# A change to a kernel

A Trainium2 kernel in Tile for eight cores. Each change is traced through the code before it is run; then its result is given, and at the end why.

## The reference

~~~python
import numpy as np
import jax
import jax.numpy as jnp
def _softmax(x, axis=-1):
    return jax.nn.softmax(x, axis=axis)
def _gelu(x):
    return jax.nn.gelu(x, approximate=True)
def _silu(x):
    return jax.nn.silu(x)
def _sigmoid(x):
    return jax.nn.sigmoid(x)
def _layernorm(x, axis=-1, eps=1e-05):
    m = jnp.mean(x, axis=axis, keepdims=True)
    v = jnp.var(x, axis=axis, keepdims=True)
    return (x - m) / jnp.sqrt(v + eps)
def _scatter_add(tgt, idx, src, axis=0):
    return tgt.at[idx].add(src)
def _segment_sum(src, seg, n):
    return jax.ops.segment_sum(src, seg, n)
kernel_name = 'mk_macaron_d1_jaxref_r4_6227c6'
def setup_float32(seed: int=0):
    np.random.seed(seed)
    _w = jnp.asarray
    def _L0_attn_setup():
        import jax, jax.numpy as jnp
        import numpy as np
        LAMBDA_0 = 1.0
        EPS = 1e-06
        key = jax.random.key(0)
        ks = jax.random.split(key, 5)
        B, T, D, H = (4, 512, 256, 128)
        x = jax.random.normal(ks[0], (B, T, D), dtype=jnp.float32)
        Wq = jax.random.normal(ks[1], (H, D), dtype=jnp.float32) * D ** (-0.5)
        Wk = jax.random.normal(ks[2], (H, D), dtype=jnp.float32) * D ** (-0.5)
        Wv = jax.random.normal(ks[3], (H, D), dtype=jnp.float32) * D ** (-0.5)
        Wo = jax.random.normal(ks[4], (D, H), dtype=jnp.float32) * H ** (-0.5)
        bq = jnp.zeros((H,), jnp.float32)
        bk = jnp.zeros((H,), jnp.float32)
        bv = jnp.zeros((H,), jnp.float32)
        bo = jnp.zeros((D,), jnp.float32)
        return {'x': x, 'Wq': Wq, 'bq': bq, 'Wk': Wk, 'bk': bk, 'Wv': Wv, 'bv': bv, 'Wo': Wo, 'bo': bo}
    _L0_attn_in = _L0_attn_setup()
    def _L0_ffn_setup():
        import jax, jax.numpy as jnp
        import numpy as np
        EMB = 256
        FF = 4 * EMB
        def _ternary(w):
            scale = jnp.maximum(jnp.mean(jnp.abs(w)), 1e-08)
            w_t = jnp.clip(jnp.round(w / scale), -1.0, 1.0)
            return w + jax.lax.stop_gradient(w_t - w)
        key = jax.random.key(0)
        kx, k1, k2, kb1, kb2 = jax.random.split(key, 5)
        x = jax.random.normal(kx, (4, 512, EMB), dtype=jnp.float32)
        lim1 = 1.0 / np.sqrt(EMB)
        lim2 = 1.0 / np.sqrt(FF)
        W1 = jax.random.uniform(k1, (FF, EMB), jnp.float32, -lim1, lim1)
        b1 = jax.random.uniform(kb1, (FF,), jnp.float32, -lim1, lim1)
        W2 = jax.random.uniform(k2, (EMB, FF), jnp.float32, -lim2, lim2)
        b2 = jax.random.uniform(kb2, (EMB,), jnp.float32, -lim2, lim2)
        return {'x': x, 'W1': W1, 'b1': b1, 'W2': W2, 'b2': b2}
    _L0_ffn_in = _L0_ffn_setup()
    _d = {'L0_attn_x': _L0_attn_in['x'], 'L0_attn_Wq': _L0_attn_in['Wq'], 'L0_attn_bq': _L0_attn_in['bq'], 'L0_attn_Wk': _L0_attn_in['Wk'], 'L0_attn_bk': _L0_attn_in['bk'], 'L0_attn_Wv': _L0_attn_in['Wv'], 'L0_attn_bv': _L0_attn_in['bv'], 'L0_attn_Wo': _L0_attn_in['Wo'], 'L0_attn_bo': _L0_attn_in['bo'], 'L0_ffn_W1': _L0_ffn_in['W1'], 'L0_ffn_b1': _L0_ffn_in['b1'], 'L0_ffn_W2': _L0_ffn_in['W2'], 'L0_ffn_b2': _L0_ffn_in['b2']}
    _x0 = _d['L0_attn_x']
    _d['L0_attn_x'] = jax.random.normal(jax.random.fold_in(jax.random.key(0), 1), (8, 1024, 256), dtype=_x0.dtype)
    del _x0
    return _d
def reference_float32(L0_attn_x, L0_attn_Wq, L0_attn_bq, L0_attn_Wk, L0_attn_bk, L0_attn_Wv, L0_attn_bv, L0_attn_Wo, L0_attn_bo, L0_ffn_W1, L0_ffn_b1, L0_ffn_W2, L0_ffn_b2):
    def _L0_attn_ref(x, Wq, bq, Wk, bk, Wv, bv, Wo, bo):
        import jax, jax.numpy as jnp
        import numpy as np
        LAMBDA_0 = 1.0
        EPS = 1e-06
        B, T, D = x.shape
        H = Wq.shape[0]
        Q = jnp.einsum('btd,hd->bth', x, Wq) + bq
        K = jnp.einsum('btd,hd->bth', x, Wk) + bk
        V = jnp.einsum('btd,hd->bth', x, Wv) + bv
        A0 = jnp.broadcast_to(jnp.eye(H, dtype=jnp.float32) / LAMBDA_0, (B, H, H))
        M0 = jnp.zeros((B, H, H), jnp.float32)
        def step(carry, qkv):
            A, M = carry
            q, k, v = qkv
            s_t = jnp.sum(k * q, axis=-1, keepdims=True)
            u = k / (jnp.linalg.norm(k, axis=-1, keepdims=True) + EPS)
            Au = jnp.einsum('bij,bj->bi', A, u)
            denom = 1.0 + jnp.sum(u * Au, axis=-1, keepdims=True)
            A = A - jnp.einsum('bi,bj->bij', Au, Au) / denom[..., None]
            z = Au / denom
            alpha = s_t * z
            M = M + jnp.einsum('bi,bj->bij', v, alpha)
            o = jnp.einsum('bij,bj->bi', M, q)
            return ((A, M), o)
        qkv = (jnp.swapaxes(Q, 0, 1), jnp.swapaxes(K, 0, 1), jnp.swapaxes(V, 0, 1))
        _, O = jax.lax.scan(step, (A0, M0), qkv)
        O = jnp.swapaxes(O, 0, 1)
        return jnp.einsum('bth,dh->btd', O, Wo) + bo
    def _L0_ffn_ref(x, W1, b1, W2, b2):
        import jax, jax.numpy as jnp
        import numpy as np
        EMB = 256
        FF = 4 * EMB
        def _ternary(w):
            scale = jnp.maximum(jnp.mean(jnp.abs(w)), 1e-08)
            w_t = jnp.clip(jnp.round(w / scale), -1.0, 1.0)
            return w + jax.lax.stop_gradient(w_t - w)
        h = jnp.einsum('bsd,fd->bsf', x, _ternary(W1)) + b1
        h = jax.nn.gelu(h, approximate=False)
        out = jnp.einsum('bsf,df->bsd', h, _ternary(W2)) + b2
        return out
    x = L0_attn_x
    x = x + 0.5 * _L0_ffn_ref(_layernorm(x, axis=-1), L0_ffn_W1, L0_ffn_b1, L0_ffn_W2, L0_ffn_b2)
    x = x + _L0_attn_ref(_layernorm(x, axis=-1), L0_attn_Wq, L0_attn_bq, L0_attn_Wk, L0_attn_bk, L0_attn_Wv, L0_attn_bv, L0_attn_Wo, L0_attn_bo)
    x = x + 0.5 * _L0_ffn_ref(_layernorm(x, axis=-1), L0_ffn_W1, L0_ffn_b1, L0_ffn_W2, L0_ffn_b2)
    return x
_drawn_inputs = setup_float32
def setup_float32(seed=0):
    import zlib
    import numpy as np
    out = dict(_drawn_inputs(seed))
    spreads = {'L0_attn_bq': (0.0, 0.1),
     'L0_attn_bk': (0.0, 0.1),
     'L0_attn_bv': (0.0, 0.1),
     'L0_attn_bo': (0.0, 2.0)}
    factors = {'L0_ffn_b1': 8.0, 'L0_ffn_b2': 200.0}
    for name, (base, spread) in spreads.items():
        noise = np.random.default_rng([zlib.crc32(name.encode()), seed]).standard_normal(out[name].shape)
        drawn = base * np.exp(spread * noise) if base else spread * noise
        out[name] = jnp.asarray(drawn.astype(out[name].dtype))
    for name, factor in factors.items():
        out[name] = (out[name] * factor).astype(out[name].dtype)
    return out
def setup_inputs():
    return {k: jnp.asarray(v).astype(jnp.bfloat16) for k, v in setup_float32(0).items()}
def reference(**inputs):
    out = reference_float32(**{k: v.astype(jnp.float32) for k, v in inputs.items()})
    return jax.tree.map(lambda v: v.astype(jnp.bfloat16), out)
~~~

## The kernel

This version passes the check below.

~~~python
from contextlib import nullcontext
import numpy as np
import concourse.bass as bass
import concourse.tile as tile
from concourse import mybir
from concourse.libnrt import PhysicalAddress, get_dma_mask_from_physical, logical_to_physical_core_id
F32, BF16, F16, U16 = mybir.dt.float32, mybir.dt.bfloat16, mybir.dt.float16, mybir.dt.uint16
ALU = mybir.AluOpType
ACTF = mybir.ActivationFunctionType
AX = mybir.AxisListType
P = 128
T = 1024
D = 256
H = 128
FF = 1024
NCH = T // P
LEVELS = (64, 32)
LEAF = 32
REP = 4
ITS_R1 = 7
ITS_LV = 5
N_LEAF = 18
PREFIX_KAPPA = {0: 1 + 3 * P, 1: 1 + 7 * P}
def input_shard_spec():
    return {"L0_attn_x": (("core_a", "core_b", "hbm"), None, None)}
def newton_coeffs(kappa, its):
    l = 1.0 / kappa
    out = []
    for k in range(its):
        c = float(np.float16(1 + l))
        hi = c * c / 4
        lo = min(l * (c - l), c - 1)
        s = 1.0 / hi
        l = lo / hi
        if k == its - 1:
            s *= 2.0 / (1 + l)
        out.append((s, c))
    return out
def richardson_steps(kappa, n):
    th, de = (kappa + 1) / 2, (kappa - 1) / 2
    roots = [th + de * np.cos((2 * i + 1) * np.pi / (2 * n)) for i in range(n)]
    order = [max(roots)]
    roots.remove(order[0])
    while roots:
        nxt = max(roots, key=lambda r: sum(np.log(abs(r - q)) for q in order))
        order.append(nxt)
        roots.remove(nxt)
    return [float(1.0 / r) for r in order]
def level_scale(b):
    return float(np.float16(1.0 / (1 + b)))
def const_tables():
    p = np.arange(P)[:, None]
    f = np.arange(P)[None, :]
    cols = {}
    parts = []
    def add(name, arr):
        arr = np.asarray(arr, np.float32).reshape(P, -1)
        cols[name] = (sum(a.shape[1] for a in parts), arr.shape[1])
        parts.append(arr)
    add("ident", p == f)
    add("flip", p + f == P - 1)
    for b in LEVELS:
        pb, fb = p // b, f // b
        same = pb == fb
        add(f"early{b}", np.stack([same & (pb % 2 == 0), same & (pb % 2 == 1)], 1) * level_scale(b))
        sib = (pb // 2 == fb // 2) & (pb != fb)
        add(f"sib{b}", np.stack([sib & (pb % 2 == 0), sib & (pb % 2 == 1)], 1))
    add("leafdiag", (p // LEAF) == (f // LEAF))
    g = np.arange(LEAF)[None, :]
    add("leafeye", (p % LEAF) == g)
    add("leafmask", np.stack([(p % LEAF) < g, (p % LEAF) > g], 1))
    add("causal", np.stack([p <= f, (P - 1 - p) <= f], 1))
    return np.concatenate(parts, 1), cols
def kernel(tc, ins, outs):
    nc = tc.nc
    PE, V, A, G, SY = nc.tensor, nc.vector, nc.scalar, nc.gpsimd, nc.sync
    x_in = ins["L0_attn_x"]
    out = outs[0]
    table_np, cols = const_tables()
    r1c = {g: newton_coeffs(PREFIX_KAPPA[g], ITS_R1) for g in (0, 1)}
    lvc = {b: newton_coeffs(1 + b, ITS_LV) for b in LEVELS}
    newton = {"neg": -1.0}
    for g in (0, 1):
        newton["x1", g] = r1c[g][0][0] * r1c[g][0][1] / PREFIX_KAPPA[g]
        for k in range(1, ITS_R1):
            newton["r1", g, k] = -r1c[g][k][1]
    for b in LEVELS:
        newton["x0", b] = level_scale(b)
        for k in range(ITS_LV):
            newton["lv", b, k] = -lvc[b][k][1]
    table = nc.inline_tensor(table_np.astype(np.float16), name="tables")
    with (
        tc.sbuf_pool(name="const", bufs=1) as cst,
        tc.sbuf_pool(name="res", bufs=1) as res,
        tc.sbuf_pool(name="work", bufs=2) as wk,
        tc.sbuf_pool(name="small", bufs=4) as sm,
        tc.psum_pool(name="ps", bufs=1) as ps,
    ):
        def behind(ins):
            return nullcontext() if ins is None else tc.issue_after(ins)
        def psum(tag, bufs, shape, dt=F32):
            return ps.tile(shape, dt, tag=tag, bufs=bufs, name=tag)
        turn = [0]
        def ps_up(shape=(P, 512), dt=F32):
            turn[0] ^= 1
            return psum(f"up{turn[0]}", 1, list(shape), dt)
        def ps_dn():
            return psum("dn", 1, [P, 2, D])
        def ps_tr(dt, n=1024):
            return psum("tr", 1, [P, n], dt)
        def ps_at(g, shape, dt=F32):
            return psum(f"at{g}", 2, shape, dt)
        with tc.block(schedule_with_timeline_sim=True):
            x_bf = cst.tile([P, NCH, D], BF16, name="x_bf")
            xv = x_in.rearrange("b (n p) d -> p (b n) d", p=P)
            w1 = cst.tile([P, 8, D], BF16, name="w1")
            w2 = cst.tile([P, 2, FF], BF16, name="w2")
            tab = cst.tile([P, table_np.shape[1]], F16, name="tab")
            SY.dma_start(out=x_bf[:, 0:4, :], in_=xv[:, 0:4, :])
            A.dma_start(out=w1[:], in_=ins["L0_ffn_W1"].rearrange("(j p) d -> p j d", p=P))
            brow = cst.tile([9, P], BF16, name="brow")
            SY.dma_start(out=brow[0:8, :], in_=ins["L0_ffn_b1"].rearrange("(j p) -> j p", p=P))
            SY.dma_start(out=brow[8:9, :], in_=ins["L0_attn_bq"][None, :])
            SY.dma_start(out=w2[:], in_=ins["L0_ffn_W2"].rearrange("(k p) f -> p k f", p=P))
            SY.dma_start(out=x_bf[:, 4:8, :], in_=xv[:, 4:8, :])
            b2o = cst.tile([1, 2 * D], BF16, name="b2o")
            SY.dma_start(out=b2o[:, 0:D], in_=ins["L0_ffn_b2"][None, :])
            SY.dma_start(out=b2o[:, D:2 * D], in_=ins["L0_attn_bo"][None, :])
            SY.dma_start(out=tab[:], in_=table[:])
            wqkv = cst.tile([P, 3, D], BF16, name="wqkv")
            for i, n in enumerate(("Wq", "Wk", "Wv")):
                SY.dma_start(out=wqkv[:, i, :], in_=ins["L0_attn_" + n][:, :])
            wo = cst.tile([P, 2, H], BF16, name="wo")
            SY.dma_start(out=wo[:], in_=ins["L0_attn_Wo"].rearrange("(k p) h -> p k h", p=P))
            bqkv = cst.tile([1, 3 * H], BF16, name="bqkv")
            for i, n in enumerate(("bq", "bk", "bv")):
                SY.dma_start(out=bqkv[:, i * H:(i + 1) * H], in_=ins["L0_attn_" + n][None, :])
            def tb(name):
                o, n = cols[name]
                return tab[:, o:o + n]
            id16 = tb("ident")
            idb = cst.tile([P, P], BF16, name="idb")
            G.memset(idb[:], 1.0)
            G.affine_select(idb[:], idb[:], [[-1, P]], ALU.is_equal, 0.0, base=0, channel_multiplier=1)
            flipb = cst.tile([P, P], BF16, name="flipb")
            G.memset(flipb[:], 1.0)
            G.affine_select(flipb[:], flipb[:], [[1, P]], ALU.is_equal, 0.0, base=-(P - 1), channel_multiplier=1)
            ones_row = cst.tile([1, P], BF16, name="ones_row")
            V.memset(ones_row[:], 1.0)
            ones_sq = cst.tile([P, P], F32, name="ones_sq")
            V.memset(ones_sq[:], 1.0)
            ones_bf = cst.tile([P, P], BF16, name="ones_bf")
            V.memset(ones_bf[:], 1.0)
            expn = cst.tile([P, 4], F32, name="expn")
            V.memset(expn[:], -0.5)
            exph = cst.tile([P, 4], F32, name="exph")
            V.memset(exph[:], 0.5)
            warm = cst.tile([P, 1], F32, name="warm")
            A.activation(warm[:], ones_sq[:, 0:1], ACTF.Gelu)
            keys = list(newton)
            ident_all = cst.tile([P, len(keys), P], F16, name="ident_all")
            scaled_np = np.eye(P)[:, None, :] * np.array([newton[k] for k in keys])[None, :, None]
            SY.dma_start(out=ident_all[:], in_=nc.inline_tensor(scaled_np.astype(np.float16), name="scaled_ident")[:])
            ident_c = {k: ident_all[:, i, :] for i, k in enumerate(keys)}
            def threshold(part, n, nm):
                tot = ps_up()
                PE.matmul(tot[:, 0:2], lhsT=ones_sq[:], rhs=part[:], start=True, stop=True)
                th = sm.tile([P, 2], F32, name=f"th_{nm}")
                V.tensor_reduce(th[:, 1:2], tot[:, 0:2], axis=AX.X, op=ALU.add)
                V.tensor_scalar(th[:, 0:1], th[:, 1:2], 1.0 / n, 1e-8, ALU.mult, ALU.max)
                return th[:, 0:1]
            def ternary(dst, src, th):
                neg = wk.tile([P, dst.shape[1], dst.shape[2]], BF16, name="neg")
                V.tensor_scalar(neg[:], src, -2.0, th, ALU.mult, ALU.is_gt)
                V.tensor_scalar(dst, src, 2.0, th, ALU.mult, ALU.is_gt)
                return V.tensor_tensor(dst, dst, neg[:], ALU.subtract).ins
            def ln_stats(src):
                stats = []
                pool_last = None
                for q in range(2):
                    mv = sm.tile([P, 2, 2], F32, name="mv")
                    for i in range(2):
                        st = sm.tile([P, 6], F32, name="bnst")
                        V.bn_stats(st[:], src[:, 2 * q + i, :])
                        last = V.bn_aggr(mv[:, i, :], st[:])
                    rstd = sm.tile([P, 2], F32, name="rstd")
                    with behind(pool_last):
                        G.tensor_scalar(rstd[:], mv[:, :, 1], 1e-5, 1.0, ALU.add, ALU.mult)
                        pool_last = G.tensor_tensor(rstd[:], rstd[:], expn[:, 0:2], ALU.pow).ins
                    stats.append((mv, rstd))
                return stats, last.ins, pool_last
            def ln_apply(src, stats, dst):
                for q, (mv, rstd) in enumerate(stats):
                    nmr = sm.tile([P, 1], F32, name="nmr")
                    V.scalar_tensor_tensor(nmr[:], mv[:, 1, 0:1], -1.0, rstd[:, 1:2], ALU.mult, ALU.mult)
                    last = V.tensor_scalar(dst[:, 2 * q, :], src[:, 2 * q, :], mv[:, 0, 0:1], rstd[:, 0:1], ALU.subtract, ALU.mult)
                    A.activation(dst[:, 2 * q + 1, :], src[:, 2 * q + 1, :], ACTF.Identity, bias=nmr[:], scale=rstd[:, 1:2])
                return last.ins
            def layernorm(src, dst):
                stats, _, last = ln_stats(src)
                ln_apply(src, stats, dst)
                return last
            def transpose_tokens(src, banks, flip_odd=False):
                dst = wk.tile([P, 2, 512], BF16, name="xnT")
                for k in range(2):
                    pt = banks[k]([P, 512], BF16)
                    for i in range(4):
                        PE.transpose(pt[:, i * P:(i + 1) * P], src[:, i, k * P:(k + 1) * P], flipb[:] if flip_odd and i % 2 else idb[:])
                    (V.tensor_copy if k else A.copy)(dst[:, k, :], pt[:])
                return dst
            bank_tr = lambda sh, dt: psum("tr", 1, sh, dt)
            bank_dn = lambda sh, dt: psum("dn", 1, sh, dt)
            bank_up = ps_up
            bank_up1 = lambda sh, dt: psum("up1", 1, sh, dt)
            bank_up0 = lambda sh, dt: psum("up0", 1, sh, dt)
            bank_at = [lambda sh, dt, g=g: ps_at(g, sh, dt) for g in (0, 1)]
            x1 = res.tile([P, NCH, D], F32, name="x1")
            x2 = x1
            xn0 = wk.tile([P, 4, D], BF16, name="xn")
            st0, last_v, last_g = ln_stats(x_bf[:, 0:4, :])
            w1t = cst.tile([P, 2, FF], BF16, name="w1t")
            pw1 = []
            for q in range(2):
                pt = ps_at(0, [P, 1024], BF16)
                for jj in range(4):
                    j = 4 * q + jj
                    for k in range(2):
                        last_t = PE.transpose(pt[:, k * 512 + jj * P:k * 512 + (jj + 1) * P], w1[:, j, k * P:(k + 1) * P], idb[:]).ins
                pw1.append(pt[:].rearrange("p (k f) -> p k f", k=2))
            part1 = sm.tile([P, 2], F32, name="part_w1")
            scr = wk.tile([P, 8, 512], BF16, name="hT")
            A.activation(scr[:, 0:2, :].rearrange("p a b -> p (a b)"), w1[:, 0:4, :].rearrange("p a b -> p (a b)"), ACTF.Abs, accum_out=part1[:, 0:1])
            with behind(last_v):
                last_v = V.tensor_reduce(part1[:, 1:2], w1[:, 4:8, :], axis=AX.XY, op=ALU.add, apply_absolute_value=True).ins
            with behind(last_v):
                last_v = ln_apply(x_bf[:, 0:4, :], st0, xn0)
            with behind(last_v), behind(last_t):
                th1 = threshold(part1, FF * D, "w1")
                last_v = ternary(w1t[:, :, 0:256], pw1[0][:, :, 0:256], th1)
            xnT0 = transpose_tokens(xn0, (bank_tr, bank_dn))
            absw = wk.tile([P, 8, 512], BF16, name="hT")
            absf = absw[:].rearrange("p a b -> p (a b)")
            w2f = w2[:].rearrange("p a b -> p (a b)")
            for q in range(1, 4):
                if q == 2:
                    with behind(last_v):
                        for h in (slice(0, 1024), slice(1024, 2048)):
                            last_v = V.tensor_scalar(absf[:, h].bitcast(U16), w2f[:, h].bitcast(U16), 0x7FFF, None, ALU.bitwise_and).ins
                with behind(last_v):
                    last_v = ternary(w1t[:, :, q * 256:(q + 1) * 256], pw1[q // 2][:, :, q % 2 * 256:(q % 2 + 1) * 256], th1)
            pt = ps_tr(BF16)
            PE.transpose(pt[:, 0:9], brow[:], idb[0:9, 0:9])
            bcol = cst.tile([P, 9], F32, name="bcol")
            V.tensor_copy(bcol[:], pt[:, 0:9])
            w2t = cst.tile([P, 8, D], BF16, name="w2t")
            def transpose_w2():
                for q in range(2):
                    pt = ps_at(1, [P, 1024], BF16)
                    for jj in range(4):
                        for k in range(2):
                            j = q * 4 + jj
                            PE.transpose(pt[:, (jj * 2 + k) * P:(jj * 2 + k + 1) * P], w2[:, k, j * P:(j + 1) * P], idb[:])
                    A.copy(w2t[:, q * 4:q * 4 + 4, :].rearrange("p a b -> p (a b)"), pt[:])
            def ternary_w2():
                tot = psum("dn", 1, [P, 512])
                for q in range(4):
                    PE.matmul(tot[:], lhsT=ones_bf[:], rhs=absf[:, q * 512:(q + 1) * 512], start=(q == 0), stop=(q == 3))
                th = sm.tile([P, 2], F32, name="th_w2")
                A.activation(absw[:, 0, :], tot[:], ACTF.Copy, accum_out=th[:, 1:2])
                V.tensor_scalar(th[:, 0:1], th[:, 1:2], 1.0 / (FF * D), 1e-8, ALU.mult, ALU.max)
                for q in range(2):
                    w = w2t[:, q * 4:q * 4 + 4, :]
                    ternary(w, w, th[:, 0:1])
            wqkvt = cst.tile([P, 2, 3 * H], BF16, name="wqkvt")
            wot = cst.tile([P, D], BF16, name="wot")
            def late_setup():
                pt = ps_tr(BF16)
                for k in range(2):
                    for i in range(3):
                        PE.transpose(pt[:, (k * 3 + i) * P:(k * 3 + i + 1) * P], wqkv[:, i, k * P:(k + 1) * P], idb[:])
                for k in range(2):
                    PE.transpose(pt[:, (6 + k) * P:(7 + k) * P], wo[:, k, :], idb[:])
                V.tensor_copy(wqkvt[:].rearrange("p a b -> p (a b)"), pt[:, 0:768])
                A.copy(wot[:], pt[:, 768:1024])
            def ffn_in(src, hf, banks):
                xn = wk.tile([P, 4, D], BF16, name="xn")
                last = layernorm(src[:, 4 * hf:4 * hf + 4, :], xn)
                return transpose_tokens(xn, banks), last
            def ffn_up(xnT, hT, js=range(8), banks=None):
                for j in js:
                    pu = banks[j % len(banks)]([P, 512], F32) if banks else ps_up()
                    for k in range(2):
                        mm = PE.matmul(pu[:], lhsT=w1t[:, k, j * P:(j + 1) * P], rhs=xnT[:, k, :], start=(k == 0), stop=(k == 1))
                    A.activation(hT[:, j, :], pu[:], ACTF.Gelu, bias=bcol[:, j:j + 1])
                return mm.ins
            def ffn_down(hT, piece, bank, src, dst):
                t, n = piece
                pd = bank([P, n, D], F32)
                for ii in range(n):
                    i = (t + ii) % 4
                    PE.matmul(pd[:, ii, :], lhsT=ones_row[:], rhs=b2o[:, 0:D], start=True, stop=False)
                    for j in range(8):
                        PE.matmul(pd[:, ii, :], lhsT=hT[:, j, i * P:(i + 1) * P], rhs=w2t[:, j, :], start=False, stop=(j == 7))
                V.scalar_tensor_tensor(dst, pd[:], 0.5, src[:, t:t + n, :], ALU.mult, ALU.add)
            uT = res.tile([P, NCH, P], F16, name="uT")
            u = res.tile([P, NCH, H], F16, name="u")
            vs = res.tile([P, NCH, H], BF16, name="vs")
            qT = res.tile([P, NCH, P], BF16, name="qT")
            wz = res.tile([P, NCH, H], F16, name="wz")
            def project(pr):
                bank = bank_at[1 if pr else 0]
                cs = (2 * pr, 2 * pr + 1)
                sl = slice(2 * pr, 2 * pr + 2)
                mv = sm.tile([P, 2, 2], F32, name="mv")
                for i in range(2):
                    st = sm.tile([P, 6], F32, name="bnst")
                    V.bn_stats(st[:], x1[:, cs[i], :])
                    V.bn_aggr(mv[:, i, :], st[:])
                rstd = sm.tile([P, 2], F32, name="rstd")
                G.tensor_scalar(rstd[:], mv[:, :, 1], 1e-5, 1.0, ALU.add, ALU.mult)
                G.tensor_tensor(rstd[:], rstd[:], expn[:, 0:2], ALU.pow)
                xb = wk.tile([P, 2, D], BF16, name="xb")
                for i in range(2):
                    V.tensor_scalar(xb[:, i, :], x1[:, cs[i], :], mv[:, i, 0:1], rstd[:, i:i + 1], ALU.subtract, ALU.mult)
                pt = bank_tr([P, 2, 2 * P], BF16)
                for i in range(2):
                    for k in range(2):
                        PE.transpose(pt[:, k, i * P:(i + 1) * P], xb[:, i, k * P:(k + 1) * P], flipb[:] if i else idb[:])
                xT = wk.tile([P, 2, 2 * P], BF16, name="xT")
                A.copy(xT[:], pt[:])
                ss = sm.tile([P, 2], F32, name="ss")
                sv = sm.tile([P, 2], F32, name="sv")
                qkv = wk.tile([P, 2, 3 * H], F32, name="qkv")
                junk = wk.tile([P, H], F32, name="junk")
                for i in range(2):
                    pk = (bank_up if pr == 3 else bank)([P, 3 * H], F32)
                    PE.matmul(pk[:], lhsT=ones_row[:], rhs=bqkv[:], start=True, stop=False)
                    for k in range(2):
                        PE.matmul(pk[:], lhsT=xT[:, k, i * P:(i + 1) * P], rhs=wqkvt[:, k, :], start=False, stop=(k == 1))
                    if pr < 2:
                        V.tensor_copy(qkv[:, i, :], pk[:])
                        V.scalar_tensor_tensor(junk[:], qkv[:, i, H:2 * H], 1.0, qkv[:, i, H:2 * H], ALU.mult, ALU.mult, accum_out=ss[:, i:i + 1])
                    else:
                        A.activation(junk[:], pk[:, H:2 * H], ACTF.Square, accum_out=ss[:, i:i + 1])
                        A.copy(qkv[:, i, :], pk[:])
                rn = sm.tile([P, 2], F32, name="rn")
                G.tensor_tensor(rn[:], ss[:], exph[:, 0:2], ALU.pow)
                V.tensor_scalar(rn[:], rn[:], 1e-6, None, ALU.add)
                V.reciprocal(rn[:], rn[:])
                A.activation(u[:, cs[0], :], qkv[:, 0, H:2 * H], ACTF.Copy, scale=rn[:, 0:1])
                V.tensor_scalar(u[:, cs[1], :], qkv[:, 1, H:2 * H], rn[:, 1:2], None, ALU.mult)
                pt = bank([P, 2, P], F16)
                for i in range(2):
                    PE.transpose(pt[:, i, :], u[:, cs[i], :], id16)
                V.tensor_copy(uT[:, sl, :], pt[:])
                qb = wk.tile([P, 2, H], BF16, name="qb")
                A.copy(qb[:], qkv[:, :, 0:H])
                pt = bank([P, 2, P], BF16)
                for i in range(2):
                    PE.transpose(pt[:, i, :], qb[:, i, :], flipb[:] if i else idb[:])
                A.copy(qT[:, sl, :], pt[:])
                for i, c in enumerate(cs):
                    V.scalar_tensor_tensor(junk[:], qkv[:, i, 0:H], 1.0, qkv[:, i, H:2 * H], ALU.mult, ALU.mult, accum_out=sv[:, i:i + 1])
                    G.tensor_scalar(vs[:, c, :], qkv[:, i, 2 * H:3 * H], sv[:, i:i + 1], 0.0, ALU.mult, ALU.add)
            def heat(g, dst, src):
                if g == 0:
                    PE.matmul(dst, lhsT=id16, rhs=src, start=True, stop=True, skip_group_check=True)
            def solve(g):
                cs = range(4 * g, 4 * g + 4)
                sl = slice(4 * g, 4 * g + 4)
                mats = [c for c in cs if c > 0]
                m0 = len(mats)
                def idc(key, n):
                    return ident_c[key].unsqueeze(1).to_broadcast([P, n, P])
                al = 1.0 / PREFIX_KAPPA[g]
                groups = [list(range(m0))[0:2], list(range(m0))[2:4]]
                S16, X = [], []
                for q, grp in enumerate(groups):
                    n = len(grp)
                    pS = ps_at(g, [P, n, P])
                    for i, m in enumerate(grp):
                        c = mats[m]
                        for j in range(c):
                            PE.matmul(pS[:, i, :], lhsT=u[:, j, :], rhs=u[:, j, :], start=(j == 0), stop=False)
                        PE.matmul(pS[:, i, :], lhsT=id16, rhs=id16, start=False, stop=True)
                    S_ = wk.tile([P, n, P], F16, name=f"S16_{g}{q}", bufs=1)
                    X_ = wk.tile([P, n, P], F16, name=f"X_{g}{q}")
                    (A.copy if q else V.tensor_copy)(S_[:], pS[:])
                    V.scalar_tensor_tensor(X_[:], S_[:], -r1c[g][0][0] * al * al, idc(("x1", g), n), ALU.mult, ALU.add)
                    S16.append(S_)
                    X.append(X_)
                for k in range(1, ITS_R1):
                    s, c_ = r1c[g][k]
                    Ts = []
                    for q, grp in enumerate(groups):
                        n = len(grp)
                        pT = ps_at(g, [P, 4, P])
                        for i in range(n):
                            PE.matmul(pT[:, i, :], lhsT=S16[q][:, i, :], rhs=X[q][:, i, :], start=True, stop=True)
                        T_ = wk.tile([P, n, P], F16, name=f"T_{g}{q}")
                        (A.copy if q else V.tensor_copy)(T_[:], pT[:, 0:n, :])
                        Ts.append(T_)
                    heat(g, pT[:, 2:2 + n, :], X[-1][:])
                    for q, grp in enumerate(groups):
                        n = len(grp)
                        pX = ps_at(g, [P, 4, P])
                        PE.matmul(pX[:, 0:n, :].rearrange("p a b -> p (a b)"), lhsT=ident_c[("r1", g, k)], rhs=X[q][:].rearrange("p a b -> p (a b)"), start=True, stop=False, skip_group_check=True)
                        for i in range(n):
                            PE.matmul(pX[:, i, :], lhsT=Ts[q][:, i, :], rhs=X[q][:, i, :], start=False, stop=True, skip_group_check=True)
                        X_ = wk.tile([P, n, P], F16, name=f"X_{g}{q}")
                        if q:
                            A.mul(X_[:], pX[:, 0:n, :], -s)
                        else:
                            V.tensor_scalar(X_[:], pX[:, 0:n, :], -s, None, ALU.mult)
                        X[q] = X_
                    heat(g, pX[:, 2:2 + n, :], Ts[-1][:])
                off = 4 - m0
                Y = wk.tile([P, 4, P], F16, name=f"Y_{g}")
                yT = wk.tile([P, 4, P], F16, name=f"yT_{g}")
                pY = ps_at(g, [P, 4, P])
                pYT = ps_at(g, [P, 4, P])
                for i, c in enumerate(cs):
                    if c == 0:
                        PE.matmul(pYT[:, i, :], lhsT=id16, rhs=uT[:, c, :], start=True, stop=True)
                        PE.matmul(pY[:, i, :], lhsT=id16, rhs=u[:, c, :], start=True, stop=True)
                    else:
                        PE.matmul(pYT[:, i, :], lhsT=X[(i - off) // 2][:, (i - off) % 2, :], rhs=uT[:, c, :], start=True, stop=True)
                        PE.matmul(pY[:, i, :], lhsT=uT[:, c, :], rhs=X[(i - off) // 2][:, (i - off) % 2, :], start=True, stop=True)
                V.tensor_copy(yT[:], pYT[:])
                A.copy(Y[:], pY[:])
                pK = ps_at(g, [P, 4, P])
                for i, c in enumerate(cs):
                    PE.matmul(pK[:, i, :], lhsT=yT[:, i, :], rhs=uT[:, c, :], start=True, stop=True)
                K = wk.tile([P, 4, P], F16, name=f"K_{g}")
                V.tensor_tensor(K[:], pK[:], id16.unsqueeze(1).to_broadcast([P, 4, P]), ALU.add)
                pair = lambda t: t[:].rearrange("p (a b) f -> p a (b f)", b=2)
                for b in LEVELS:
                    early = tb(f"early{b}").unsqueeze(1).to_broadcast([P, 2, 2 * P])
                    sib = tb(f"sib{b}").unsqueeze(1).to_broadcast([P, 2, 2 * P])
                    Km = wk.tile([P, 4, P], F16, name=f"Km_{g}")
                    V.tensor_tensor(pair(Km), pair(K), early, ALU.mult)
                    T_ = wk.tile([P, 2, P], F16, name=f"LT_{g}")
                    V.tensor_tensor(T_[:], pair(Km)[:, :, 0:P], pair(Km)[:, :, P:2 * P], ALU.add)
                    C = wk.tile([P, 4, P], F16, name=f"C_{g}")
                    V.tensor_tensor(pair(C), pair(K), sib, ALU.mult)
                    X_ = ident_c["x0", b].unsqueeze(1).to_broadcast([P, 2, P])
                    for k in range(ITS_LV):
                        s, c_ = lvc[b][k]
                        minus_c = ident_c["lv", b, k]
                        if k < ITS_LV - 1:
                            pT = ps_at(g, [P, 2, P])
                            PE.matmul(pT[:], lhsT=minus_c, rhs=T_[:], start=True, stop=False, skip_group_check=True)
                            for i in range(2):
                                PE.matmul(pT[:, i, :], lhsT=T_[:, i, :], rhs=T_[:, i, :], start=False, stop=True, skip_group_check=True)
                        pX = psum(f"up{g}", 1, [P, 2, P])
                        PE.matmul(pX[:], lhsT=minus_c, rhs=X_[:] if k else X_, start=True, stop=False, skip_group_check=True)
                        for i in range(2):
                            PE.matmul(pX[:, i, :], lhsT=T_[:, i, :], rhs=X_[:, i, :], start=False, stop=True, skip_group_check=True)
                        if k < ITS_LV - 1:
                            T_ = wk.tile([P, 2, P], F16, name=f"LT_{g}")
                            V.tensor_scalar(T_[:], pT[:], -s, None, ALU.mult)
                        X_ = wk.tile([P, 2, P], F16, name=f"LX_{g}")
                        A.mul(X_[:], pX[:], -s)
                    Xi = X_
                    pE = ps_at(g, [P, 4, P])
                    for i in range(2):
                        PE.matmul(pair(pE)[:, i, :], lhsT=Xi[:, i, :], rhs=pair(C)[:, i, :], start=True, stop=True)
                    E = wk.tile([P, 4, P], F16, name=f"E_{g}")
                    A.copy(E[:], pE[:])
                    pK = ps_at(g, [P, 4, P])
                    PE.matmul(pK[:], lhsT=ident_c["neg"], rhs=K[:], start=True, stop=False, skip_group_check=True)
                    for i in range(4):
                        PE.matmul(pK[:, i, :], lhsT=C[:, i, :], rhs=E[:, i, :], start=False, stop=True, skip_group_check=True)
                    K2 = wk.tile([P, 4, P], F16, name=f"K_{g}")
                    A.mul(K2[:], pK[:], -1.0)
                    K = K2
                    pY = psum("tr" if g else "dn", 1, [P, 4, P])
                    PE.matmul(pY[:], lhsT=ident_c["neg"], rhs=Y[:], start=True, stop=False, skip_group_check=True)
                    for i in range(4):
                        PE.matmul(pY[:, i, :], lhsT=E[:, i, :], rhs=Y[:, i, :], start=False, stop=True, skip_group_check=True)
                    Y2 = wk.tile([P, 4, P], F16, name=f"Y_{g}")
                    A.mul(Y2[:], pY[:], -1.0)
                    Y = Y2
                Kd = wk.tile([P, 4, P], F16, name=f"Kd_{g}", bufs=1)
                V.tensor_tensor(Kd[:], K[:], tb("leafdiag").unsqueeze(1).to_broadcast([P, 4, P]), ALU.mult)
                pL = ps_at(g, [P, 4, LEAF])
                eye = tb("leafeye")
                for i in range(4):
                    PE.matmul(pL[:, i, :], lhsT=Kd[:, i, :], rhs=eye, start=(i == 0), stop=False, skip_group_check=True)
                lmask = tb("leafmask").unsqueeze(1).to_broadcast([P, 2, 2 * LEAF])
                pr = lambda t: t[:].rearrange("p (a b) f -> p a (b f)", b=2)
                nrep = REP if g else 1
                pZw = psum(f"up{g}", 1, [P, nrep, 4 * LEAF])
                pZ = pZw[:, 0, :].rearrange("p (a f) -> p a f", a=4)
                wide = lambda t: t[:].rearrange("p a f -> p (a f)").unsqueeze(1).to_broadcast([P, nrep, 4 * LEAF])
                PE.matmul(pZ, lhsT=id16, rhs=eye.unsqueeze(1).to_broadcast([P, 4, LEAF]), start=True, stop=False, skip_group_check=True)
                steps = richardson_steps(1.0 + LEAF, N_LEAF)
                for k, om in enumerate(steps):
                    dl = wk.tile([P, 4, LEAF], F16, name=f"dl_{g}")
                    V.scalar_tensor_tensor(pr(dl), pr(pL), -om, lmask, ALU.mult, ALU.mult)
                    for i in range(4):
                        PE.matmul(pL[:, i, :], lhsT=Kd[:, i, :], rhs=dl[:, i, :], start=False, stop=(k == N_LEAF - 1), skip_group_check=True)
                    PE.matmul(pZw[:], lhsT=id16, rhs=wide(dl), start=False, stop=(k == N_LEAF - 1), skip_group_check=True)
                Zd = wk.tile([P, 4, P], F16, name=f"Zd_{g}", bufs=1)
                nb = P // LEAF
                leafdiag = tb("leafdiag").rearrange("p (j f) -> p j f", j=nb).unsqueeze(1)
                for h in range(2):
                    V.tensor_tensor(Zd[:, 2 * h:2 * h + 2, :].rearrange("p a (j f) -> p a j f", j=nb),
                                    pZ[:, 2 * h:2 * h + 2, :].unsqueeze(2).to_broadcast([P, 2, nb, LEAF]), leafdiag.to_broadcast([P, 2, nb, LEAF]), ALU.mult)
                dd = wk.tile([P, 4, LEAF], F32, name=f"lm_{g}")
                V.tensor_tensor(dd[:], pL[:], eye.unsqueeze(1).to_broadcast([P, 4, LEAF]), ALU.mult)
                rd = sm.tile([P, 4], F32, name=f"rd_{g}", bufs=1)
                V.tensor_reduce(rd[:], dd[:], axis=AX.X, op=ALU.add)
                V.reciprocal(rd[:], rd[:])
                pW = ps_at(g, [P, 4, P])
                pWT = ps_at(g, [P, 4, P])
                for i, c in enumerate(cs):
                    PE.matmul(pWT[:, i, :], lhsT=Y[:, i, :], rhs=Zd[:, i, :], start=True, stop=True)
                for i, c in enumerate(cs):
                    PE.matmul(pW[:, i, :], lhsT=Zd[:, i, :], rhs=Y[:, i, :], start=True, stop=True)
                wT = wk.tile([P, 4, P], F16, name=f"wT_{g}", bufs=1)
                V.tensor_copy(wT[:, 0:2, :], pWT[:, 0:2, :])
                A.copy(wT[:, 2:4, :], pWT[:, 2:4, :])
                for i, c in enumerate(cs):
                    if i % 2:
                        V.tensor_scalar(wz[:, c, :], pW[:, i, :], rd[:, i:i + 1], None, ALU.mult)
                    else:
                        A.activation(wz[:, c, :], pW[:, i, :], ACTF.Copy, scale=rd[:, i:i + 1])
                return wT, rd
            def combine(g, st):
                wT, rd = st
                cs = range(4 * g, 4 * g + 4)
                sl = slice(4 * g, 4 * g + 4)
                mats = [c for c in cs if c > 0]
                m0 = len(mats)
                off = 4 - m0
                pair = lambda t: t[:].rearrange("p (a b) f -> p a (b f)", b=2)
                pM = ps_at(g, [P, m0, P])
                for i, c in enumerate(mats):
                    for j in range(c):
                        PE.matmul(pM[:, i, :], lhsT=wz[:, j, :], rhs=vs[:, j, :], start=(j == 0), stop=(j == c - 1))
                M = wk.tile([P, m0, P], BF16, name=f"M_{g}", bufs=1)
                A.copy(M[:], pM[:])
                pP = ps_at(g, [P, 4, P])
                for i, c in enumerate(cs):
                    PE.matmul(pP[:, i, :], lhsT=wT[:, i, :], rhs=qT[:, c, :], start=True, stop=True)
                Pm = wk.tile([P, 4, P], BF16, name=f"Pm_{g}", bufs=1)
                causal = tb("causal")
                for i in range(4):
                    V.scalar_tensor_tensor(Pm[:, i, :], pP[:, i, :], rd[:, i:i + 1], causal[:, i % 2 * P:(i % 2 + 1) * P], ALU.mult, ALU.mult)
                pO = ps_at(g, [P, 4, P])
                for i, c in enumerate(cs):
                    PE.matmul(pO[:, i, :], lhsT=vs[:, c, :], rhs=Pm[:, i, :], start=True, stop=(c == 0))
                    if c > 0:
                        PE.matmul(pO[:, i, :], lhsT=M[:, i - off, :], rhs=qT[:, c, :], start=False, stop=True)
                oT = wk.tile([P, 4, P], BF16, name=f"oT_{g}", bufs=1)
                V.tensor_copy(oT[:, 0:2, :], pO[:, 0:2, :])
                A.copy(oT[:, 2:4, :], pO[:, 2:4, :])
                for i2 in range(2):
                    pd = ps_at(g, [P, 2, D])
                    for ii in range(2):
                        PE.matmul(pd[:, ii, :], lhsT=ones_row[:], rhs=b2o[:, D:2 * D], start=True, stop=False)
                        PE.matmul(pd[:, ii, :], lhsT=oT[:, 2 * i2 + ii, :], rhs=wot[:], start=False, stop=True)
                    o = slice(4 * g + 2 * i2, 4 * g + 2 * i2 + 2)
                    V.tensor_tensor(x2[:, o, :], pd[:], x1[:, o, :], ALU.add)
            x1v = lambda pr: x1[:, 2 * pr:2 * pr + 2, :]
            transpose_w2()
            hT0 = wk.tile([P, 8, 512], BF16, name="hT")
            last_t = ffn_up(xnT0, hT0, range(0, 3))
            with behind(last_t), behind(last_v):
                ternary_w2()
            ffn_up(xnT0, hT0, range(3, 8))
            late_setup()
            with behind(last_v), behind(last_g):
                xnT1, last = ffn_in(x_bf, 1, (bank_tr, bank_at[0]))
            for pr in range(2):
                ffn_down(hT0, (2 * pr, 2), bank_at[1] if pr % 2 else bank_dn, x_bf, x1v(pr))
                with tc.high_priority():
                    project(pr)
            hT1 = wk.tile([P, 8, 512], BF16, name="hT")
            ffn_up(xnT1, hT1)
            for pr in range(2, 4):
                ffn_down(hT1, (2 * pr, 2), bank_up if pr % 2 else bank_dn, x_bf, x1v(pr))
                with tc.high_priority():
                    project(pr)
            with tc.high_priority():
                st0 = solve(0)
            st1 = solve(1)
            with tc.high_priority():
                combine(1, st1)
            combine(0, st0)
            pieces = [(0, 2), (2, 2), (4, 2), (6, 1), (7, 1)]
            yo = [res.tile([P, n, D], BF16, name=f"yo{i}") for i, (t, n) in enumerate(pieces)]
            every = [res.tile([P, 7, n, D], BF16, name=f"every{i}") for i, (t, n) in enumerate(pieces)]
            def ffn_pair(pr):
                g = pr // 2
                sl = slice(2 * pr, 2 * pr + 2)
                mv = sm.tile([P, 2, 2], F32, name="mv")
                for i in range(2):
                    st = sm.tile([P, 6], F32, name="bnst")
                    V.bn_stats(st[:], x2[:, 2 * pr + i, :])
                    V.bn_aggr(mv[:, i, :], st[:])
                rstd = sm.tile([P, 2], F32, name="rstd")
                G.tensor_scalar(rstd[:], mv[:, :, 1], 1e-5, 1.0, ALU.add, ALU.mult)
                G.tensor_tensor(rstd[:], rstd[:], expn[:, 0:2], ALU.pow)
                xn = wk.tile([P, 2, D], BF16, name="xn2", bufs=4)
                for i in range(2):
                    V.tensor_scalar(xn[:, i, :], x2[:, 2 * pr + i, :], mv[:, i, 0:1], rstd[:, i:i + 1], ALU.subtract, ALU.mult)
                pt = (bank_tr if g else bank_dn)([P, 2, 2, P], BF16)
                for k in range(2):
                    for i in range(2):
                        PE.transpose(pt[:, k, i, :], xn[:, i, k * P:(k + 1) * P], idb[:])
                xnT = wk.tile([P, 2, 2 * P], BF16, name="xnT2", bufs=4)
                V.tensor_copy(xnT[:].rearrange("p a b -> p (a b)"), pt[:].rearrange("p a b c -> p (a b c)"))
                hT = wk.tile([P, 8, 2 * P], BF16, name="hT2", bufs=3)
                for j in range(8):
                    pu = (bank_at[g] if j % 2 else ((bank_up0, bank_up1)[g]))([P, 2 * P], F32)
                    for k in range(2):
                        PE.matmul(pu[:], lhsT=w1t[:, k, j * P:(j + 1) * P], rhs=xnT[:, k, :], start=(k == 0), stop=(k == 1))
                    A.activation(hT[:, j, :], pu[:], ACTF.Gelu, bias=bcol[:, j:j + 1])
                for grp in (((0,), (1,)) if pr == 3 else ((0, 1),)):
                    pd = (bank_at[0] if g else bank_dn)([P, 2, D], F32)
                    for ii in grp:
                        PE.matmul(pd[:, ii, :], lhsT=ones_row[:], rhs=b2o[:, 0:D], start=True, stop=False)
                        for j in range(8):
                            PE.matmul(pd[:, ii, :], lhsT=hT[:, j, ii * P:(ii + 1) * P], rhs=w2t[:, j, :], start=False, stop=(j == 7))
                    n = len(grp)
                    dst = yo[pr][:] if pr < 3 else yo[3 + grp[0]][:]
                    V.scalar_tensor_tensor(dst, pd[:, grp[0]:grp[0] + n, :], 0.5, x2[:, 2 * pr + grp[0]:2 * pr + grp[0] + n, :], ALU.mult, ALU.add)
            for pr in range(4):
                ffn_pair(pr)
        ov = out.rearrange("r (n p) d -> p r n d", p=P)
        with tc.collective(replica_groups=[list(range(8))], shared_outs=[e[:] for e in every], sems=len(pieces)) as cc:
            for i, (t, n) in enumerate(pieces):
                for arm in tc.SwitchCoreId([mybir.EngineType.Pool, mybir.EngineType.SP], n=256):
                    rank = arm.logical % 8
                    me = arm.pa.phys
                    if rank:
                        root = logical_to_physical_core_id(arm.logical - rank, arm.node_id_4, trn_type="TRN2")
                        pa = PhysicalAddress.from_phys(root, node_id=arm.node_id_4)
                        cc.remote_dma(every[i][:, rank - 1].rearrange("p n d -> p (n d)"), yo[i][:].rearrange("p n d -> p (n d)"), remote_sem=cc.sems[i], pid=pa.pnc, routing_id=pa.rid, dma_engine_mask=get_dma_mask_from_physical(me, root))
                    else:
                        if i == 0:
                            cc.wait_entry_barrier(synchronizes=[every[0][:]])
                        SY.dma_start(out=ov[:, 0, t:t + n], in_=yo[i][:])
                        inc = 0
                        for r in range(1, 8):
                            src = logical_to_physical_core_id(arm.logical + r, arm.node_id_4, trn_type="TRN2")
                            inc += bin(get_dma_mask_from_physical(src, me)).count("1")
                        cc.wait_inc(cc.sems[i], inc, acquire=[every[i][:]])
                        for m in range(n):
                            SY.dma_start(out=ov[:, 1:8, t + m], in_=every[i][:, :, m])
~~~

## The check

Each version is built for the chip and then run in the instruction-level simulator with its race detector on. The run must end, and the outputs must be finite and agree with the reference within bounds. A version can fail by a data race, a semaphore race, a deadlock, NaN or inf, wrong values, a read of memory that it has not written, or a refusal by the build. The simulator fills memory that was never written with NaN and refuses most reads of bytes that still belong to an earlier tile. Tile gives a tile its slot at its first write; tiles of one tag take their slots in the order in which the code first writes them, while other ready work may be reordered; a deadlock over slots is found when the kernel is built. The race detector takes semaphore waits and drains, with what follows from them, as order. Queue order serves between TensorE's matmuls and transposes, except in the row-tile case below; on another engine it does not order a compute instruction's write after an earlier compute instruction's read, whatever the distance. It also counts as data races, when nothing orders them, two engines on one PSUM bank and 32-partition quadrant, reads included; two matmuls from different row tiles of one tiling mode into one bank and quadrant; and two Pool instructions in which different Q7 cores both read or both write the same 16 partitions, the cores being counted from each operand's start partition. A wait on an engine's compute instruction covers its earlier compute instructions. Most reads of SBUF or PSUM bytes last written under another tensor's name are refused, padding included.

## Change 1, to the kernel above

~~~diff
--- before.py
+++ after.py
@@ -483,12 +483,14 @@
                     Y = Y2
                 Kd = wk.tile([P, 4, P], F16, name=f"Kd_{g}", bufs=1)
                 V.tensor_tensor(Kd[:], K[:], tb("leafdiag").unsqueeze(1).to_broadcast([P, 4, P]), ALU.mult)
-                pL = ps_at(g, [P, 4, LEAF])
+                pLw = ps_at(g, [P, REP, 4 * LEAF])
+                pL = pLw[:, 0, :].rearrange("p (a f) -> p a f", a=4)
                 eye = tb("leafeye")
                 for i in range(4):
                     PE.matmul(pL[:, i, :], lhsT=Kd[:, i, :], rhs=eye, start=(i == 0), stop=False, skip_group_check=True)
                 lmask = tb("leafmask").unsqueeze(1).to_broadcast([P, 2, 2 * LEAF])
                 pr = lambda t: t[:].rearrange("p (a b) f -> p a (b f)", b=2)
+                pLp = pLw[:, 0, :].rearrange("p (a bf) -> p a bf", a=2)
                 nrep = REP if g else 1
                 pZw = psum(f"up{g}", 1, [P, nrep, 4 * LEAF])
                 pZ = pZw[:, 0, :].rearrange("p (a f) -> p a f", a=4)
@@ -497,10 +499,12 @@
                 steps = richardson_steps(1.0 + LEAF, N_LEAF)
                 for k, om in enumerate(steps):
                     dl = wk.tile([P, 4, LEAF], F16, name=f"dl_{g}")
-                    V.scalar_tensor_tensor(pr(dl), pr(pL), -om, lmask, ALU.mult, ALU.mult)
+                    V.scalar_tensor_tensor(pr(dl), pLp, -om, lmask, ALU.mult, ALU.mult)
                     for i in range(4):
                         PE.matmul(pL[:, i, :], lhsT=Kd[:, i, :], rhs=dl[:, i, :], start=False, stop=(k == N_LEAF - 1), skip_group_check=True)
                     PE.matmul(pZw[:], lhsT=id16, rhs=wide(dl), start=False, stop=(k == N_LEAF - 1), skip_group_check=True)
+                    if g:
+                        PE.matmul(pLw[:, 1:3, :], lhsT=id16, rhs=wide(dl)[:, 0:2, :], start=False, stop=(k == N_LEAF - 1), skip_group_check=True)
                 Zd = wk.tile([P, 4, P], F16, name=f"Zd_{g}", bufs=1)
                 nb = P // LEAF
                 leafdiag = tb("leafdiag").rearrange("p (j f) -> p j f", j=nb).unsqueeze(1)
@@ -508,7 +512,7 @@
                     V.tensor_tensor(Zd[:, 2 * h:2 * h + 2, :].rearrange("p a (j f) -> p a j f", j=nb),
                                     pZ[:, 2 * h:2 * h + 2, :].unsqueeze(2).to_broadcast([P, 2, nb, LEAF]), leafdiag.to_broadcast([P, 2, nb, LEAF]), ALU.mult)
                 dd = wk.tile([P, 4, LEAF], F32, name=f"lm_{g}")
-                V.tensor_tensor(dd[:], pL[:], eye.unsqueeze(1).to_broadcast([P, 4, LEAF]), ALU.mult)
+                V.tensor_tensor(dd[:], pL, eye.unsqueeze(1).to_broadcast([P, 4, LEAF]), ALU.mult)
                 rd = sm.tile([P, 4], F32, name=f"rd_{g}", bufs=1)
                 V.tensor_reduce(rd[:], dd[:], axis=AX.X, op=ALU.add)
                 V.reciprocal(rd[:], rd[:])
~~~

### Trace

1. Hunks in order.
 - Hunk 1: the tile `pL` of shape [P,4,32] becomes `pLw` of shape [P,4,128] F32, tag `at{g}`. `pL` is now the view [P,4,32] of row 0. `pLp` is a view [P,2,64] of the same row.
 - Hunk 2: the VectorE read takes `pLp` in place of `pr(pL)`. For g=1 an extra matmul per step writes `pLw[:, 1:3, :]` (256 columns).
 - Hunk 3: `dd` reads `pL` without `[:]`.

2. Space. Old `pL` held 4*32*4 = 512 B per partition, and `pLw` holds 4*128*4 = 2048 B, exactly one bank. Tag `at{g}` already carries `[P, 4, P]` F32 tiles of 2048 B. The tags are at0 (2), at1 (2), up0, up1, dn and tr, which makes 8 banks, as before. No space is added.

3. Views. `pLw[:, 0, :]` is [P,128]. Split "(a f)" with a=4, it gives f=32, so `pL[:, i, :]` covers columns 32i to 32i+31, the same as the old layout. Split "(a bf)" with a=2, it gives bf=64, matching `pr(dl)` and `lmask`, both [P,2,64]. In the old `pr`, group a joined blocks 2a and 2a+1, so it covered columns 64a to 64a+63, the same columns. `pL` is an AP, and its remaining uses index it or pass it whole to `tensor_tensor` as an [P,4,32] operand, so no `t[:]` call is left that needs a tile. `pr` is still defined for `dl`.

4. New operand. `wide(dl)` for g=1 is [P,4,128] with step 0 in dim 1, and slicing 0:2 leaves [P,2,128]. The output `pLw[:, 1:3, :]` is [P,2,128]. There are 256 moving columns, below 512, in one bank, with F16 stationary `id16` and F16 moving. For g=0 the name `wide` yields one row, but the new line sits under `if g:`. The operands are legal.

5. Does the new matmul accumulate onto never-written bytes, since it has `start=False`? The opening matmul at i=0 has `start=(i == 0)` and writes columns 0-31 on all four quadrants. The Trainium skill's PSUM page says such a matmul clears the bits of the whole 2 KiB bank in the quadrants written. Matmuls i=1..3 set bits on columns 32-127 only.
 - At k=0 the new matmul finds columns 128-383 clear, overwrites them and sets their bits.
 - At k=1 to k=17 it adds onto its own data.
 Nothing stale enters, and columns 384-511 are never touched.

6. Could the new matmul run before that clearing matmul? Its operand `dl` at k=0 comes from `V.scalar_tensor_tensor(pr(dl), pLp, ...)`, which reads all four opening matmuls' results. So the clear comes first. No later `start=True` hits this bank while `pLw` lives, so the `pL` accumulation keeps its bits.

7. Are the values of `pL` disturbed? Columns 0-127 and 128-383 are disjoint, and bits are kept per column. `pL` at k receives only Kd·dl as before. Columns 128-383 collect sums of `dl`, finite, and no line reads them; `dd` reads row 0 only.

8. Bank conflict: VectorE at step k+1 reads `pLp` while the added matmul of step k may still be writing the same bank and quadrants. Byte ranges alone would give no dependency, so does anything order them? The framework tracks same-bank accesses of two engines within one tensor by bank and makes the later wait. Both accesses belong to tensor `pLw`, so VectorE at k=1 waits for the added matmul of k=0. At the end, k=17, the `dd` read of `pL` waits for the last added matmul in the same way. In the other direction, the matmul of k consumes `dl` of k, which exists only after VectorE's read at k. This order closes both sides.

9. Against neighbours on TensorE: the `pZw` matmul writes up1, a different bank. The Kd matmuls share `pLw` with the new one; all are full 128-row matmuls on one engine, so queue order serves.

10. Slots. `dl_1` has 2 buffers. The new matmul adds one reader of `dl` at k, so the write of `dl` at k+2 waits for it too. That matmul needs only `dl` of k and the bank, both available, so no cycle arises. `pLw` occupies one of two at1 slots from the first Kd matmul to `dd`, as `pL` did. `pW` and `pWT` come later in code: one takes the other slot and the second takes the slot freed after `dd`. `dd` depends on neither, so the wait ends.

11. The last `stop` flag is set at k=17 on the new matmul, with `skip_group_check=True` covering the interleaved groups. VectorE takes only one PSUM input in both altered instructions, with `lmask` and `eye` in SBUF.

12. Weighing: no fault is found. The change reads as extra TensorE work that keeps the array busy, with discarded results. The riskiest new access is the write of `pLw[:, 1:3, :]` in the bank VectorE reads next; same-tensor bank tracking orders it, and `start=(i == 0)` settles its bits. The forecast is a pass.

Verdict before the run: it passes the check (chance of passing: 94 in 100).

### Result

The version passed the check.

## Why change 1 passed

A near version produced NaN or inf:

~~~text
concourse.bass_interp.WorkerFailure: Worker process crashed during simulation: 1 (exit code 1), 2 (exit code 1), 3 (exit code 1), 4 (exit code 1), 5 (exit code 1), 6 (exit code 1), 7 (exit code 1), 8 (exit code 1)
Worker 1 raised bass_rust.NonfiniteError: rd_1_1719 has 128 nonfinite elements, 100%
(The other workers' errors are in this exception's `raised`, and on stderr.)
~~~

From that version to this one:

~~~diff
--- before.py
+++ after.py
@@ -505,5 +505,5 @@
                     PE.matmul(pZw[:], lhsT=id16, rhs=wide(dl), start=False, stop=(k == N_LEAF - 1), skip_group_check=True)
                     if g:
-                        PE.matmul(pLw[:, 1:3, :], lhsT=id16, rhs=wide(dl)[:, 0:2, :], start=True, stop=True, skip_group_check=True)
+                        PE.matmul(pLw[:, 1:3, :], lhsT=id16, rhs=wide(dl)[:, 0:2, :], start=False, stop=(k == N_LEAF - 1), skip_group_check=True)
                 Zd = wk.tile([P, 4, P], F16, name=f"Zd_{g}", bufs=1)
                 nb = P // LEAF
~~~

The place most likely to break is the PSUM bank that `pLw` now shares between the leaf recurrence in row 0 and the added matmul into rows 1 and 2. The recurrence runs across all 18 steps with `start=False`, so the bits of its 128 columns must stay set from the opening matmuls to the last step. The line that keeps this right is the added matmul's `start=False, stop=(k == N_LEAF - 1)`.

By the Trainium skill's PSUM page, a matmul that starts a group clears the bits of the whole 2 KiB bank in the quadrants it writes, not only of its own columns. With `start=True` in the near version, each step cleared the bits of row 0. The next step's matmuls with `lhsT=Kd[:, i, :]` then overwrote `pL` instead of adding. The diagonal taken into `dd` was no longer the accumulated one, and `rd` is its reciprocal. The message names `rd_1_1719` with 128 nonfinite elements, 100%; likely each is the reciprocal of a zero diagonal sum. The suffix 1 fits `if g:`.

In the passing version the added columns' bits are clear after the opening matmul, so step 0 overwrites and later steps add, into columns that nothing reads.

On a chip. No chip run of this version is shown, and a pass in the simulator leaves that open.

The trace in hindsight. The forecast was right. Steps 5 and 6 decided it: the bank-wide clear comes only from the opening matmul, before `dl` of step 0 exists, and no later `start=True` reaches the bank. Step 7 rightly kept row 0 apart. Step 5's "Matmuls i=1..3 set bits on columns 32-127 only" holds, since columns 0-31 are set at i=0. Step 8 rests on Tile's same-bank tracking within one tensor, and the clean run settles that doubt for the simulator.

To carry over. When a matmul is added into a PSUM bank that holds an open accumulation, check its `start` flag against every column of the bank in the quadrants written, not just its own columns.
